# A change to a kernel

A Trainium2 kernel in Tile for eight cores. Each change is traced through the code before it is run; then its result is given, and at the end why.

## The inputs

From the reference program:

~~~python
kernel_name = 'mk_adaln_d1_jaxref_r8_2581e8'
~~~

The reference program's inputs, by name, type and shape, before any split over the cores:

~~~text
L0_attn_x: bfloat16 [16, 512, 128]
L0_attn_Wq: bfloat16 [128, 128]
L0_attn_bq: bfloat16 [128]
L0_attn_Wk: bfloat16 [128, 128]
L0_attn_bk: bfloat16 [128]
L0_attn_Wv: bfloat16 [128, 128]
L0_attn_bv: bfloat16 [128]
L0_attn_Wo: bfloat16 [128, 128]
L0_attn_bo: bfloat16 [128]
L0_attn_ln_g: bfloat16 [128]
L0_attn_ln_b: bfloat16 [128]
L0_ffn_router_w: bfloat16 [128, 8]
L0_ffn_w_in: bfloat16 [8, 128, 128]
L0_ffn_b_in: bfloat16 [8, 128]
L0_ffn_w_out: bfloat16 [8, 128, 128]
L0_ffn_b_out: bfloat16 [8, 128]
L0_c: bfloat16 [16, 128]
L0_wmod: bfloat16 [128, 768]
~~~

## The kernel

This version passes the check below. Lines that stand in the diff are not repeated here, as marked.

~~~python
import concourse.bass as bass
import concourse.tile as tile
from concourse import mybir
from concourse.libnrt import (
    PhysicalAddress,
    get_dma_mask_from_physical,
    logical_to_physical_core_id,
)
F32 = mybir.dt.float32
BF16 = mybir.dt.bfloat16
ACT = mybir.ActivationFunctionType
ALU = mybir.AluOpType
AX = mybir.AxisListType
ENG = mybir.EngineType
N_CORES = 8
S = 2
P = 128
J = 4
JH = 2
C = 128
H = 16
D = 8
E = 8
T = J * P
EPS = 1e-5
def input_shard_spec():
    mesh = ("core_a", "core_b", "hbm")
    return {"L0_attn_x": (mesh, None, None), "L0_c": (mesh, None)}
def kernel(tc, ins, outs):
    nc = tc.nc
    out = outs[0]
    pe, act, dve, pool_e, sp = nc.tensor, nc.scalar, nc.vector, nc.gpsimd, nc.sync
    with (
# ... lines 34 to 47 stand in the diff
        w_out = sb.tile([P, E, C], BF16, name="w_out")
# ... lines 49 to 113 stand in the diff
            for j in range(J):
                dve.bn_stats(out=st[:, j, :], in_=x_sb[:, s, j, :])
            for j in range(J):
# ... lines 117 to 142 stand in the diff
                          start=part == 0, stop=part == 1)
        modc = sb.tile([P, 5, S], F32, name="modc")
# ... lines 145 to 158 stand in the diff
            dve.tensor_scalar(out=gs[:], in0=ga_c, scalar1=0.0, scalar2=2.0, op0=ALU.is_ge, op1=ALU.mult)
# ... lines 160 to 190 stand in the diff
                              rhs=wmod[:, 5 * C :], start=part == 0, stop=part == 1)
            sgn = sb.tile([P, S, C], F32, name="sgn")
            dve.tensor_scalar(out=sgn[:], in0=gb_ps[:], scalar1=0.0, scalar2=0.5, op0=ALU.is_ge, op1=ALU.subtract)
            grow = sb.tile([P, S, C], F32, name="grow")
            act.activation(out=grow[:], in_=gb_ps[:], func=ACT.Abs, scale=2.0)
            dve.scalar_tensor_tensor(out=grow[:], in0=grow[:], scalar=0.5, in1=sgn[:], op0=ALU.max, op1=ALU.mult)
            wo_s = sb.tile([P, S, E, C], BF16, name="wo_s")
            for s in range(S):
# ... lines 199 to 358 stand in the diff
        dst = out.rearrange("(r s) (p h j) c -> s h p r j c", s=S, h=2, j=JH)
        pieces = [(s, h) for s in range(S) for h in range(2)]
        with tc.collective(replica_groups=[list(range(N_CORES))], shared_outs=[land[:]], sems=len(pieces)) as cc:
            for arm in tc.SwitchCoreId([ENG.Pool, ENG.SP], n=128):
                me = arm.logical % N_CORES
                if me == 0:
                    cc.wait_entry_barrier(synchronizes=[])
                    for i, (s, h) in enumerate(pieces):
                        total = 0
                        for r in range(1, N_CORES):
                            src_phys = logical_to_physical_core_id(arm.logical + r)
                            total += bin(get_dma_mask_from_physical(src_phys, arm.pa.phys)).count("1")
                        sp.dma_start(out=dst[s, h][:, 0], in_=y_sb[s][h][:])
                        zone = land[:, 1:, s, h * JH : (h + 1) * JH, :]
                        cc.wait_inc(cc.sems[i], total, acquire=[zone])
                        sp.dma_start(out=dst[s, h][:, 1:], in_=zone)
                else:
                    root = PhysicalAddress.from_phys(logical_to_physical_core_id(arm.logical - me))
                    mask_e = get_dma_mask_from_physical(arm.pa.phys, root.phys)
                    for i, (s, h) in enumerate(pieces):
                        cc.remote_dma(land[:, me, s, h * JH : (h + 1) * JH, :], y_sb[s][h][:],
                                      remote_sem=cc.sems[i], pid=root.pnc, routing_id=root.rid,
                                      dma_engine_mask=mask_e)
~~~

## The check

Each version is built for the chip and then run in the instruction-level simulator with its race detector on. The run must end, and the outputs must be finite and agree with the reference within bounds. A version can fail by a data race, a semaphore race, a deadlock, NaN or inf, wrong values, a read of memory that it has not written, or a refusal by the build. The simulator fills memory that was never written with NaN and refuses most reads of bytes that still belong to an earlier tile. Tile gives a tile its slot at its first write; tiles of one tag take their slots in the order in which the code first writes them, while other ready work may be reordered; a deadlock over slots is found when the kernel is built.

## Change 1, to the kernel above

~~~diff
--- before.py
+++ after.py
@@ -34,14 +34,15 @@
         tc.tile_pool(name="sb", bufs=1) as sb,
         tc.tile_pool(name="work", bufs=2) as wk,
         tc.tile_pool(name="hbuf", bufs=4) as hb,
-        tc.psum_pool(name="ps", bufs=8) as ps,
+        tc.psum_pool(name="ps", bufs=1) as ps,
     ):
-        def bank(name, shape=(P, 512), dt=F32):
-            return ps.tile(list(shape), dt, name=name, tag="bank")
+        def bank(s, i, name, shape=(P, 512), dt=F32):
+            return ps.tile(list(shape), dt, name=name, tag=f"bank{s}{i}")
         act.preload_act_table_set("natural_log_exp_and_others")
         x_sb = sb.tile([P, S, J, C], BF16, name="x_sb")
         wnat = sb.tile([P, 4, C], BF16, name="wnat")
-        rows = sb.tile([16, C], BF16, name="rows")
+        colb = sb.tile([P, 16], BF16, name="colb")
+        cT = sb.tile([P, S], BF16, name="cT")
         wmod = sb.tile([P, 6 * C], BF16, name="wmod")
         rw = sb.tile([P, E], BF16, name="rw")
         w_in = sb.tile([P, E, C], BF16, name="w_in")
@@ -49,65 +50,66 @@
         b_out = sb.tile([E, C], BF16, name="b_out")
         land = sb.tile([P, N_CORES, S, J, C], BF16, name="land")
         x_in = ins["L0_attn_x"]
-        def row(n):
-            return ins[n].rearrange("(o c) -> o c", o=1)
+        def col(n):
+            return ins[n].rearrange("(c o) -> c o", o=1)
+        act.dma_start(out=cT[:], in_=ins["L0_c"].rearrange("s c -> c s"))
         sp.dma_start(out=x_sb[:, 0], in_=x_in[0].rearrange("(p j) c -> p j c", j=J))
-        act.dma_start(out=rows[8:10, :], in_=ins["L0_c"][:, :])
-        sp.dma_start(out=rows[0:8, :], in_=ins["L0_ffn_b_in"][:, :])
-        act.dma_start(out=rows[10:11, :], in_=row("L0_attn_ln_g"))
-        sp.dma_start(out=rows[11:12, :], in_=row("L0_attn_ln_b"))
-        act.dma_start(out=rows[12:13, :], in_=row("L0_attn_bq"))
-        sp.dma_start(out=rows[13:14, :], in_=row("L0_attn_bv"))
-        act.dma_start(out=rows[14:15, :], in_=row("L0_attn_bo"))
+        act.dma_start(out=wmod[:], in_=ins["L0_wmod"][:, :])
         sp.dma_start(out=wnat[:, 0, :], in_=ins["L0_attn_Wk"][:, :])
-        act.dma_start(out=wmod[:], in_=ins["L0_wmod"][:, :])
+        sp.dma_start(out=wnat[:, 1, :], in_=ins["L0_attn_Wq"][:, :])
         sp.dma_start(out=x_sb[:, 1], in_=x_in[1].rearrange("(p j) c -> p j c", j=J))
-        act.dma_start(out=wnat[:, 1, :], in_=ins["L0_attn_Wq"][:, :])
         sp.dma_start(out=wnat[:, 2, :], in_=ins["L0_attn_Wv"][:, :])
-        act.dma_start(out=wnat[:, 3, :], in_=ins["L0_attn_Wo"][:, :])
+        sp.dma_start(out=colb[:, 12:13], in_=col("L0_attn_bq"))
+        sp.dma_start(out=colb[:, 13:14], in_=col("L0_attn_bv"))
+        sp.dma_start(out=wnat[:, 3, :], in_=ins["L0_attn_Wo"][:, :])
+        sp.dma_start(out=colb[:, 10:11], in_=col("L0_attn_ln_g"))
+        sp.dma_start(out=colb[:, 11:12], in_=col("L0_attn_ln_b"))
+        sp.dma_start(out=colb[:, 14:15], in_=col("L0_attn_bo"))
+        sp.dma_start(out=w_out[:], in_=ins["L0_ffn_w_out"].rearrange("e h d -> h e d"))
         sp.dma_start(out=w_in[:], in_=ins["L0_ffn_w_in"].rearrange("e d h -> d e h"))
         sp.dma_start(out=rw[:], in_=ins["L0_ffn_router_w"][:, :])
-        act.dma_start(out=w_out[:], in_=ins["L0_ffn_w_out"].rearrange("e h d -> h e d"))
+        sp.dma_start(out=colb[:, 0:8], in_=ins["L0_ffn_b_in"].rearrange("e h -> h e"))
         sp.dma_start(out=b_out[:], in_=ins["L0_ffn_b_out"][:, :])
         ci = sb.tile([P, 2, P], BF16, name="ci")
         cmat, ident = ci[:, 0, :], ci[:, 1, :]
-        pool_e.memset(ident, 1.0)
+        eps = sb.tile([P, 1], F32, name="eps")
+        inv_c = sb.tile([P, P], BF16, name="inv_c")
+        headones = sb.tile([P, H], BF16, name="headones")
+        spread = sb.tile([P, J, H, D], BF16, name="spread")
+        dve.memset(ident, 1.0)
+        dve.memset(eps[:], EPS)
+        dve.memset(headones[:], 1.0)
+        dve.memset(spread[:], 1.0)
+        dve.memset(inv_c[:], 1.0 / C)
+        nqm, gates, vs = [], [], []
+        for s in range(S):
+            nqm.append(sb.tile([P, P], BF16, name=f"nqm{s}"))
+            dve.memset(nqm[s][:, J * H :], 0.0)
+            vs.append(sb.tile([P, J, C + 1], BF16, name=f"v{s}"))
+            dve.memset(vs[s][:, :, C : C + 1], 1.0)
+        inv_blk = sb.tile([P, J, P], BF16, name="inv_blk")
+        dve.memset(inv_blk[:], 0.0)
+        for j in range(J):
+            dve.memset(inv_blk[:, j, 32 * j : 32 * j + 32], 1.0 / C)
+        hsel = sb.tile([P, J, 2, J, H], BF16, name="hsel")
+        dve.memset(hsel[:], 0.0)
+        zeros = sb.tile([P, P], BF16, name="zeros")
+        dve.memset(zeros[:], 0.0)
+        for s in range(S):
+            gates.append(sb.tile([P, J, P], BF16, name=f"gates{s}"))
+            dve.memset(gates[s][:], 0.0)
+        bo_s = sb.tile([P, S, C], BF16, name="bo_s")
+        dve.memset(bo_s[:], 0.0)
         pool_e.affine_select(out=ident, in_=ident, pattern=[[-1, P]], compare_op=ALU.is_equal,
                              fill=0.0, base=0, channel_multiplier=1)
-        eps = sb.tile([P, 1], F32, name="eps")
-        pool_e.memset(eps[:], EPS)
-        headones = sb.tile([P, H], BF16, name="headones")
-        pool_e.memset(headones[:], 1.0)
         pool_e.affine_select(out=headones[:], in_=headones[:], pattern=[[-D, H]], compare_op=ALU.is_ge,
                              fill=0.0, base=0, channel_multiplier=1)
         pool_e.affine_select(out=headones[:], in_=headones[:], pattern=[[D, H]], compare_op=ALU.is_ge,
                              fill=0.0, base=D - 1, channel_multiplier=-1)
-        mask = sb.tile([P, H, D], BF16, name="mask")
-        pool_e.tensor_copy(out=mask[:], in_=headones[:].unsqueeze(2).to_broadcast([P, H, D]))
-        maskf = mask[:].rearrange("p h d -> p (h d)")
-        spread = sb.tile([P, J, H, D], BF16, name="spread")
-        pool_e.memset(spread[:], 1.0)
-        pool_e.affine_select(out=spread[:], in_=spread[:], pattern=[[-H, J], [-1, H], [0, D]],
-                             compare_op=ALU.is_equal, fill=0.0, base=0, channel_multiplier=1)
-        nqm, gates, vs = [], [], []
-        for s in range(S):
-            nqm.append(sb.tile([P, P], BF16, name=f"nqm{s}"))
-            pool_e.memset(nqm[s][:, J * H :], 0.0)
-            vs.append(sb.tile([P, J, C + 1], BF16, name=f"v{s}"))
-            pool_e.memset(vs[s][:, :, C : C + 1], 1.0)
-        inv_c = sb.tile([P, P], BF16, name="inv_c")
-        pool_e.memset(inv_c[:], 1.0 / C)
-        pool_e.tensor_tensor(out=cmat, in0=ident, in1=inv_c[:], op=ALU.subtract)
-        zeros = sb.tile([P, P], BF16, name="zeros")
-        pool_e.memset(zeros[:], 0.0)
-        for s in range(S):
-            gates.append(sb.tile([P, J, P], BF16, name=f"gates{s}"))
-            pool_e.memset(gates[s][:], 0.0)
-        bo_s = sb.tile([P, S, C], BF16, name="bo_s")
-        pool_e.memset(bo_s[:], 0.0)
         ident4 = ident.unsqueeze(1).to_broadcast([P, J, P])
         xn = [sb.tile([P, J, C], BF16, name=f"xn{s}") for s in range(S)]
-        def norm1(s):
+        ln1 = [None] * S
+        def stats1(s):
             st = wk.tile([P, J, 6], F32, name="st")
             mv = wk.tile([P, J, 2], F32, name="mv")
             rstd = wk.tile([P, J], F32, name="rstd")
@@ -117,26 +119,23 @@
                 dve.bn_aggr(out=mv[:, j, :], in_=st[:, j, :])
             act.activation(out=rstd[:], in_=mv[:, :, 1], func=ACT.Ln, bias=eps[:])
             act.activation(out=rstd[:], in_=rstd[:], func=ACT.Exp, scale=-0.5)
-            for j in range(J):
-                dve.tensor_scalar(out=xn[s][:, j, :], in0=x_sb[:, s, j, :], scalar1=mv[:, j, 0:1],
-                                  scalar2=rstd[:, j : j + 1], op0=ALU.subtract, op1=ALU.mult)
-        norm1(0)
-        col_ps = bank("col_ps", (P, 16), BF16)
-        pe.transpose(col_ps[:, 0:15], rows[0:15, :], ident[0:15, 0:15])
-        cols = sb.tile([P, 16], F32, name="cols")
-        dve.tensor_copy(out=cols[:, 0:15], in_=col_ps[:, 0:15])
-        b_in_c, c_c, g_c, lb_c, bq_c = cols[:, 0:8], cols[:, 8:10], cols[:, 10:11], cols[:, 11:12], cols[:, 12:13]
+            ln1[s] = (mv, rstd)
+        def norm1(s, j, eng):
+            mv, rstd = ln1[s]
+            eng.tensor_scalar(out=xn[s][:, j, :], in0=x_sb[:, s, j, :], scalar1=mv[:, j, 0:1],
+                              scalar2=rstd[:, j : j + 1], op0=ALU.subtract, op1=ALU.mult)
+        stats1(0)
         cm = sb.tile([P, S], F32, name="cm")
-        dve.tensor_scalar(out=cm[:], in0=c_c, scalar1=-80.0, scalar2=None, op0=ALU.max)
+        dve.tensor_scalar(out=cm[:], in0=cT[:], scalar1=-80.0, scalar2=None, op0=ALU.max)
         act.activation(out=cm[:], in_=cm[:], func=ACT.Exp, scale=-1.0)
         dve.tensor_scalar(out=cm[:], in0=cm[:], scalar1=1.0, scalar2=None, op0=ALU.add)
         dve.reciprocal(out=cm[:], in_=cm[:])
         sil = sb.tile([P, S], F32, name="sil")
-        dve.tensor_tensor(out=sil[:], in0=cm[:], in1=c_c, op=ALU.mult)
+        dve.tensor_tensor(out=sil[:], in0=cm[:], in1=cT[:], op=ALU.mult)
         sc = sb.tile([P, 2, S], BF16, name="sc")
         dve.tensor_copy(out=sc[:, 0, :], in_=sil[:])
         dve.tensor_tensor(out=sc[:, 1, :], in0=sil[:], in1=sc[:, 0, :], op=ALU.subtract)
-        mod_ps = bank("mod_ps", (P, 5, S))
+        mod_ps = bank(1, 3, "mod_ps", (P, 5, S))
         for blk in range(5):
             for part in range(2):
                 pe.matmul(mod_ps[:, blk, :], lhsT=wmod[:, blk * C : (blk + 1) * C], rhs=sc[:, part, :],
@@ -145,14 +144,34 @@
         dve.tensor_copy(out=modc[:], in_=mod_ps[:])
         dve.tensor_scalar(out=modc[:, 1::3, :], in0=modc[:, 1::3, :], scalar1=1.0, scalar2=None, op0=ALU.add)
         sa_c, ca_c, ga_c, sb_c, cb_c = (modc[:, i, :] for i in range(5))
-        wT_ps = bank("wT_ps", (P, 4, C), BF16)
+        for j in range(J):
+            norm1(0, j, pool_e if j == 3 else dve)
+        wT_ps = bank(1, 2, "wT_ps", (P, 4, C), BF16)
         for i in range(3):
             pe.transpose(wT_ps[:, i, :], wnat[:, i, :], ident)
         wT = sb.tile([P, 4, C], BF16, name="wT")
         act.copy(out=wT[:, 0:3, :], in_=wT_ps[:, 0:3, :])
         WK, WQ, WV, WO = (wT[:, i, :] for i in range(4))
-        norm1(1)
-        def late_prep():
+        cols = sb.tile([P, 16], F32, name="cols")
+        dve.tensor_copy(out=cols[:, 8:15], in_=colb[:, 8:15])
+        g_c, lb_c, bq_c = cols[:, 10:11], cols[:, 11:12], cols[:, 12:13]
+        stats1(1)
+        for j in range(J):
+            norm1(1, j, pool_e if j >= 2 else dve)
+        pool_e.affine_select(out=spread[:], in_=spread[:], pattern=[[-H, J], [-1, H], [0, D]],
+                             compare_op=ALU.is_equal, fill=0.0, base=0, channel_multiplier=1)
+        mask = sb.tile([P, H, D], BF16, name="mask")
+        pool_e.tensor_copy(out=mask[:], in_=headones[:].unsqueeze(2).to_broadcast([P, H, D]))
+        maskf = mask[:].rearrange("p h d -> p (h d)")
+        for j in range(J):
+            pool_e.tensor_copy(out=hsel[:, j, :, j, :], in_=headones[:].unsqueeze(1).to_broadcast([P, 2, H]))
+        pool_e.tensor_tensor(out=cmat, in0=ident, in1=inv_c[:], op=ALU.subtract)
+        bv_ps = bank(1, 1, "bv_ps", (P, C))
+        pe.matmul(bv_ps[:], lhsT=colb[:, 13:14].to_broadcast([P, P]), rhs=ident, start=True, stop=True)
+        bvm = sb.tile([P, C], F32, name="bvm")
+        dve.tensor_tensor(out=bvm[:], in0=maskf, in1=bv_ps[:], op=ALU.mult)
+        prep = {}
+        def prep_wo():
             gt = sb.tile([P, S], F32, name="gt")
             dve.scalar_tensor_tensor(out=gt[:], in0=ga_c, scalar=-1.0, in1=ga_c, op0=ALU.mult, op1=ALU.max)
             gs = sb.tile([P, S], F32, name="gs")
@@ -160,31 +179,42 @@
             dve.tensor_scalar(out=gt[:], in0=gt[:], scalar1=0.25, scalar2=None, op0=ALU.max)
             gac = sb.tile([P, S], F32, name="gac")
             dve.scalar_tensor_tensor(out=gac[:], in0=gs[:], scalar=-1.0, in1=gt[:], op0=ALU.add, op1=ALU.mult)
-            pe.transpose(wT_ps[:, 3, :], wnat[:, 3, :], ident)
-            act.copy(out=WO, in_=wT_ps[:, 3, :])
+            prep["gac"] = gac
             wog = sb.tile([P, S, C], BF16, name="wog")
             wo2 = sb.tile([P, S, 2, C], BF16, name="wo2")
-            wo2_ps = bank("wo2_ps", (P, S, 2, C))
+            rhsM = sb.tile([P, S, 3, C], BF16, name="rhsM")
+            wo2_ps = bank(1, 0, "wo2_ps", (P, S, 2, C))
             for s in range(S):
                 pool_e.tensor_scalar(out=wog[:, s, :], in0=wnat[:, 3, :], scalar1=gac[:, s : s + 1], scalar2=None,
                                      op0=ALU.mult)
+                pool_e.tensor_copy(out=rhsM[:, s, 0, :], in_=cmat)
                 pe.matmul(wo2_ps[:, s].rearrange("p a c -> p (a c)"), lhsT=wog[:, s, :],
                           rhs=ci[:].rearrange("p a c -> p (a c)"), start=True, stop=True)
             act.activation(out=wo2[:], in_=wo2_ps[:], func=ACT.Copy, scale=g_c)
-            lb_bf = sb.tile([P, 1], BF16, name="lb_bf")
-            dve.tensor_copy(out=lb_bf[:], in_=lb_c)
-            bp_ps = bank("bp_ps", (P, 1))
-            pe.matmul(bp_ps[:], lhsT=WO, rhs=lb_bf[:], start=True, stop=True)
+            wo3_ps = bank(1, 1, "wo3_ps", (P, S, 2, C))
+            pe.matmul(wo3_ps[:].rearrange("p s a c -> p (s a c)"), lhsT=cmat,
+                      rhs=wo2[:].rearrange("p s a c -> p (s a c)"), start=True, stop=True)
+            act.copy(out=rhsM[:, :, 1:3, :], in_=wo3_ps[:])
+            prep["rhsM"] = rhsM
+        def prep_x():
+            gac = prep["gac"]
+            woT_ps = bank(1, 2, "woT_ps", (P, C), BF16)
+            pe.transpose(woT_ps[:], wnat[:, 3, :], ident)
+            act.copy(out=WO, in_=woT_ps[:])
+            bp_ps = bank(1, 3, "bp_ps", (P, 1))
+            pe.matmul(bp_ps[:], lhsT=WO, rhs=colb[:, 11:12], start=True, stop=True)
             bp = sb.tile([P, S], F32, name="bp")
             dve.scalar_tensor_tensor(out=bp[:], in0=cols[:, 14:15].to_broadcast([P, S]), scalar=bp_ps[:], in1=gac[:],
                                      op0=ALU.add, op1=ALU.mult)
-            xbT = sb.tile([P, S, J, P], BF16, name="xbT")
-            for s in range(S):
-                xt_ps = bank("xt_ps", (P, J, P), BF16)
-                for j in range(J):
-                    pe.transpose(xt_ps[:, j, :], x_sb[:, s, j, :], ident)
-                dve.tensor_scalar(out=xbT[:, s], in0=xt_ps[:], scalar1=bp[:, s : s + 1], scalar2=None, op0=ALU.add)
-            gb_ps = bank("gb_ps", (P, S, C))
+            prep["bp"] = bp
+            prep["xbT"] = sb.tile([P, S, J, P], BF16, name="xbT")
+        def prep_xbT(s):
+            xt_ps = bank(s, 3, "xt_ps", (P, J, P), BF16)
+            for j in range(J):
+                pe.transpose(xt_ps[:, j, :], x_sb[:, s, j, :], ident)
+            act.activation(out=prep["xbT"][:, s], in_=xt_ps[:], func=ACT.Identity, bias=prep["bp"][:, s : s + 1])
+        def prep_ffn():
+            gb_ps = bank(1, 1, "gb_ps", (P, S, C))
             for s in range(S):
                 for part in range(2):
                     pe.matmul(gb_ps[:, s, :], lhsT=sc[:, part, s : s + 1].to_broadcast([P, P]),
@@ -199,160 +229,211 @@
                 pool_e.tensor_tensor(out=wo_s[:, s], in0=w_out[:],
                                      in1=grow[:, s : s + 1, :].to_broadcast([P, E, C]), op=ALU.mult)
                 pool_e.tensor_tensor(out=bo_s[0:E, s, :], in0=b_out[:], in1=grow[0:E, s, :], op=ALU.mult)
+            prep["wo_s"] = wo_s
             sbb = sb.tile([P, S], BF16, name="sbb")
             dve.tensor_copy(out=sbb[:], in_=sb_c)
-            bi_ps = bank("bi_ps", (P, E, S))
+            bi_ps = bank(1, 2, "bi_ps", (P, E, S))
             for e in range(E):
                 pe.matmul(bi_ps[:, e, :], lhsT=w_in[:, e, :], rhs=sbb[:], start=True, stop=True)
             b_in_s = sb.tile([P, E, S], F32, name="b_in_s")
-            dve.tensor_tensor(out=b_in_s[:], in0=bi_ps[:], in1=b_in_c.unsqueeze(2).to_broadcast([P, E, S]), op=ALU.add)
-            return wo2, xbT, wo_s, sbb, b_in_s
-        bv_ps = bank("bv_ps", (P, C))
-        pe.matmul(bv_ps[:], lhsT=ident[0:15, 13:14].to_broadcast([15, P]), rhs=rows[0:15, :], start=True, stop=True)
-        bvm = sb.tile([P, C], F32, name="bvm")
-        dve.tensor_tensor(out=bvm[:], in0=maskf, in1=bv_ps[:], op=ALU.mult)
-        onT = [sb.tile([P, J, P], BF16, name=f"onT{s}") for s in range(S)]
+            dve.tensor_tensor(out=b_in_s[:], in0=bi_ps[:], in1=colb[:, 0:8].unsqueeze(2).to_broadcast([P, E, S]), op=ALU.add)
+            prep["sbb"], prep["b_in_s"] = sbb, b_in_s
+        eqr = [sb.tile([P, J, P], BF16, name=f"eqr{s}") for s in range(S)]
+        mst = [sb.tile([P, 3, C], BF16, name=f"mst{s}") for s in range(S)]
         h2T = [sb.tile([P, J, P], BF16, name=f"h2T{s}") for s in range(S)]
+        gT = [sb.tile([P, J, P], BF16, name=f"gT{s}") for s in range(S)]
+        g_sb = [sb.tile([P, E, T], BF16, name=f"g_sb{s}") for s in range(S)]
         y_sb = [[sb.tile([P, JH, C], BF16, name=f"y{s}_{h}") for h in range(2)] for s in range(S)]
-        hT = [None] * S
-        eqT = [None] * S
-        ek = [None] * S
-        def qkv(s):
-            t_ps = bank("t_ps", (P, J, P), BF16)
+        n_ps_gates = [3, 0]
+        lasts = [None] * S
+        def flat(ap):
+            return ap.rearrange("p j t -> p (j t)")
+        def rstd_rows(s, cen_ps, i_var, i_r):
+            sq = wk.tile([P, J, P], BF16, name="sq")
+            act.activation(out=flat(sq[:]), in_=cen_ps[:], func=ACT.Square)
+            var_ps = bank(s, i_var, "var_ps", (P, P))
+            for j in range(J):
+                pe.matmul(var_ps[:], lhsT=inv_blk[:, j, :], rhs=sq[:, j, :], start=j == 0, stop=j == J - 1)
+            yield
+            lv = wk.tile([P, P], F32, name="lv")
+            act.activation(out=lv[:], in_=var_ps[:], func=ACT.Ln, bias=eps[:])
+            r = wk.tile([P, P], BF16, name="r")
+            act.activation(out=r[:], in_=lv[:], func=ACT.Exp, scale=-0.5)
+            r_ps = bank(s, i_r, "r_ps", (P, J, P))
+            for j in range(J):
+                pe.matmul(r_ps[:, j, :], lhsT=ident[:, 32 * j : 32 * j + 1].to_broadcast([P, P]), rhs=r[:],
+                          start=True, stop=True)
+            yield r_ps
+        def chain(s):
+            t_ps = bank(s, 0, "t_ps", (P, J, P), BF16)
             for j in range(J):
                 pe.transpose(t_ps[:, j, :], xn[s][:, j, :], ident)
-            hT[s] = wk.tile([P, J, P], BF16, name="hT")
-            act.activation(out=hT[s][:], in_=t_ps[:], func=ACT.Identity, bias=sa_c[:, s : s + 1], scale=ca_c[:, s : s + 1])
-            kT_ps = bank("kT_ps")
-            pe.matmul(kT_ps[:], lhsT=WK, rhs=hT[s][:], start=True, stop=True)
+            hT = wk.tile([P, J, P], BF16, name="hT")
+            act.activation(out=hT[:], in_=t_ps[:], func=ACT.Identity, bias=sa_c[:, s : s + 1], scale=ca_c[:, s : s + 1])
+            yield
+            q_ps = bank(s, 2, "q_ps")
+            pe.matmul(q_ps[:], lhsT=colb[:, 12:13].to_broadcast([P, P]), rhs=ident4, start=True, stop=False)
+            kT_ps = bank(s, 1, "kT_ps")
+            pe.matmul(kT_ps[:], lhsT=WK, rhs=hT[:], start=True, stop=True)
+            for j in range(J):
+                pe.matmul(q_ps[:, j * C : (j + 1) * C], lhsT=hT[:, j, :], rhs=WQ, start=False, stop=j == J - 1)
             nkm = wk.tile([P, 1], BF16, name="nkm")
             dve.tensor_reduce(out=nkm[:], in_=kT_ps[:], axis=AX.X, op=ALU.max, negate=True)
-            q_ps = bank("q_ps")
-            pe.matmul(q_ps[:], lhsT=ident[0:15, 12:13].to_broadcast([15, P]),
-                      rhs=rows[0:15, :].unsqueeze(1).to_broadcast([15, J, C]), start=True, stop=False)
-            for j in range(J):
-                pe.matmul(q_ps[:, j * C : (j + 1) * C], lhsT=hT[s][:, j, :], rhs=WQ, start=False, stop=j == J - 1)
             dve.tensor_reduce(out=nqm[s][:, 0 : J * H], in_=q_ps[:].rearrange("p (g d) -> p g d", d=D), axis=AX.X,
                               op=ALU.max, negate=True)
-            v_ps = bank("v_ps")
-            for j in range(J):
-                pe.matmul(v_ps[:, j * C : (j + 1) * C], lhsT=hT[s][:, j, :], rhs=WV, start=True, stop=True)
+            v_ps = bank(s, 3, "v_ps")
+            for j in range(J):
+                pe.matmul(v_ps[:, j * C : (j + 1) * C], lhsT=hT[:, j, :], rhs=WV, start=True, stop=True)
             act.copy(out=vs[s][:, :, 0:C], in_=v_ps[:].rearrange("p (j c) -> p j c", j=J))
-            k_ps = bank("k_ps")
-            pe.matmul(k_ps[:], lhsT=nkm[:].to_broadcast([P, P]), rhs=ident4, start=True, stop=False)
-            for j in range(J):
-                pe.matmul(k_ps[:, j * C : (j + 1) * C], lhsT=hT[s][:, j, :], rhs=WK, start=False, stop=j == J - 1)
-            ek[s] = wk.tile([P, J, C], BF16, name="ek")
-            act.activation(out=ek[s][:], in_=k_ps[:], func=ACT.Exp)
-            qT_ps = bank("qT_ps")
-            pe.matmul(qT_ps[:], lhsT=WQ, rhs=hT[s][:], start=True, stop=False)
-            nqT_ps = bank("nqT_ps", (P, P), BF16)
+            yield
+            k_ps = bank(s, 0, "k_ps")
+            for j in range(J):
+                pe.matmul(k_ps[:, j * C : (j + 1) * C], lhsT=hT[:, j, :], rhs=WK, start=True, stop=False)
+            pe.matmul(k_ps[:], lhsT=nkm[:].to_broadcast([P, P]), rhs=ident4, start=False, stop=True)
+            ek = wk.tile([P, J, C], BF16, name="ek")
+            act.activation(out=ek[:], in_=k_ps[:], func=ACT.Exp)
+            qT_ps = bank(s, 1, "qT_ps")
+            pe.matmul(qT_ps[:], lhsT=WQ, rhs=hT[:], start=True, stop=False)
+            nqT_ps = bank(s, 2, "nqT_ps", (P, P), BF16)
             pe.transpose(nqT_ps[:], nqm[s][:], ident)
             nqT = wk.tile([P, P], BF16, name="nqT")
             dve.tensor_copy(out=nqT[:], in_=nqT_ps[:])
             for j in range(J):
                 pe.matmul(qT_ps[:, j * P : (j + 1) * P], lhsT=spread[:, j].rearrange("k h d -> k (h d)"), rhs=nqT[:],
                           start=False, stop=j == J - 1)
-            eqT[s] = wk.tile([P, J, P], BF16, name="eqT")
-            act.activation(out=eqT[s][:], in_=qT_ps[:], func=ACT.Exp, bias=bq_c)
-        def rstd_rows(cen_ps, name):
-            sq = wk.tile([P, T], BF16, name="sq")
-            act.activation(out=sq[:], in_=cen_ps[:], func=ACT.Square)
-            var_ps = bank("var_ps")
-            pe.matmul(var_ps[:], lhsT=inv_c[:], rhs=sq[:], start=True, stop=True)
-            r = wk.tile([P, T], F32, name="r")
-            act.activation(out=r[:], in_=var_ps[:], func=ACT.Ln, bias=eps[:])
-            act.activation(out=r[:], in_=r[:], func=ACT.Exp, scale=-0.5)
-            return r
-        def attend(s):
-            st_ps = bank("st_ps", (P, C + 1))
-            for j in range(J):
-                pe.matmul(st_ps[:], lhsT=ek[s][:, j, :], rhs=vs[s][:, j, :], start=j == 0, stop=j == J - 1)
+            yield
+            eqT = wk.tile([P, J, P], BF16, name="eqT")
+            act.activation(out=eqT[:], in_=qT_ps[:], func=ACT.Exp, bias=bq_c)
+            st_ps = bank(s, 3, "st_ps", (P, C + 1))
+            for j in range(J):
+                pe.matmul(st_ps[:], lhsT=ek[:, j, :], rhs=vs[s][:, j, :], start=j == 0, stop=j == J - 1)
             rk = wk.tile([P, 1], F32, name="rk")
             dve.reciprocal(out=rk[:], in_=st_ps[:, C : C + 1])
             stt = wk.tile([P, C], F32, name="stt")
             dve.scalar_tensor_tensor(out=stt[:], in0=st_ps[:, 0:C], scalar=rk[:], in1=maskf, op0=ALU.mult, op1=ALU.mult)
             state = wk.tile([P, C], BF16, name="state")
             dve.tensor_tensor(out=state[:], in0=stt[:], in1=bvm[:], op=ALU.add)
-            den_ps = bank("den_ps")
-            pe.matmul(den_ps[:], lhsT=maskf, rhs=eqT[s][:], start=True, stop=True)
-            rden = wk.tile([P, T], F32, name="rden")
-            act.activation(out=rden[:], in_=den_ps[:], func=ACT.Ln)
-            act.activation(out=rden[:], in_=rden[:], func=ACT.Exp, scale=-1.0)
-            o_ps = bank("o_ps")
-            pe.matmul(o_ps[:], lhsT=state[:], rhs=eqT[s][:], start=True, stop=True)
-            oT = wk.tile([P, T], BF16, name="oT")
-            dve.tensor_tensor(out=oT[:], in0=o_ps[:], in1=rden[:], op=ALU.mult)
-            oc_ps = bank("oc_ps")
-            pe.matmul(oc_ps[:], lhsT=cmat, rhs=oT[:], start=True, stop=True)
-            r = rstd_rows(oc_ps, "o")
-            dve.tensor_tensor(out=onT[s][:].rearrange("p j t -> p (j t)"), in0=oc_ps[:], in1=r[:], op=ALU.mult)
-        def route(s):
-            xc_ps = bank("xc_ps")
-            pe.matmul(xc_ps[:], lhsT=cmat, rhs=xbT[:, s], start=True, stop=False)
-            pe.matmul(xc_ps[:], lhsT=wo2[:, s, 0, :], rhs=onT[s][:], start=False, stop=True)
-            r = rstd_rows(xc_ps, "x")
-            dve.scalar_tensor_tensor(out=h2T[s][:].rearrange("p j t -> p (j t)"), in0=xc_ps[:], scalar=cb_c[:, s : s + 1],
-                                     in1=r[:], op0=ALU.mult, op1=ALU.mult)
-            l_ps = bank("l_ps", (P, J, E))
-            pe.matmul(l_ps[:], lhsT=sbb[:, s : s + 1].to_broadcast([P, P]),
+            yield
+            den_ps = bank(s, 2, "den_ps", (P, P))
+            for j in range(J):
+                pe.matmul(den_ps[:], lhsT=hsel[:, j].rearrange("p a j h -> p (a j h)"), rhs=eqT[:, j, :],
+                          start=j == 0, stop=j == J - 1)
+            ld = wk.tile([P, P], F32, name="ld")
+            act.activation(out=ld[:], in_=den_ps[:], func=ACT.Ln)
+            rd = wk.tile([P, P], BF16, name="rd")
+            act.activation(out=rd[:], in_=ld[:], func=ACT.Exp, scale=-1.0)
+            sT_ps = bank(s, 3, "sT_ps", (P, C), BF16)
+            pe.transpose(sT_ps[:], state[:], ident)
+            sT = wk.tile([P, C], BF16, name="sT")
+            dve.tensor_copy(out=sT[:], in_=sT_ps[:])
+            yield
+            rd_ps = bank(s, 0, "rd_ps", (P, J, P))
+            for j in range(J):
+                pe.matmul(rd_ps[:, j, :], lhsT=spread[:, j].rearrange("k h d -> k (h d)"), rhs=rd[:], start=True, stop=True)
+            m_ps = bank(s, 1, "m_ps", (P, 3 * C))
+            pe.matmul(m_ps[:], lhsT=sT[:], rhs=prep["rhsM"][:, s].rearrange("p a c -> p (a c)"), start=True, stop=True)
+            act.copy(out=mst[s][:].rearrange("p a c -> p (a c)"), in_=m_ps[:])
+            eqn = wk.tile([P, J, P], BF16, name="eqn")
+            dve.tensor_tensor(out=eqn[:], in0=eqT[:], in1=rd_ps[:], op=ALU.mult)
+            yield
+            oc_ps = bank(s, 2, "oc_ps")
+            pe.matmul(oc_ps[:], lhsT=mst[s][:, 0, :], rhs=eqn[:], start=True, stop=True)
+            for r_ps in rstd_rows(s, oc_ps, 3, 0):
+                yield
+            dve.tensor_tensor(out=eqr[s][:], in0=eqn[:], in1=r_ps[:], op=ALU.mult)
+            xc_ps = bank(s, 1, "xc_ps")
+            pe.matmul(xc_ps[:], lhsT=cmat, rhs=prep["xbT"][:, s], start=True, stop=False)
+            pe.matmul(xc_ps[:], lhsT=mst[s][:, 1, :], rhs=eqr[s][:], start=False, stop=True)
+            yield
+            first = True
+            for r_ps in rstd_rows(s, xc_ps, 3, 0):
+                if first:
+                    xc = wk.tile([P, J, P], BF16, name="xc")
+                    act.activation(out=flat(xc[:]), in_=xc_ps[:], func=ACT.Copy, scale=cb_c[:, s : s + 1])
+                    first = False
+                yield
+            dve.tensor_tensor(out=h2T[s][:], in0=xc[:], in1=r_ps[:], op=ALU.mult)
+            l_ps = bank(s, 2, "l_ps", (P, J, E))
+            pe.matmul(l_ps[:], lhsT=prep["sbb"][:, s : s + 1].to_broadcast([P, P]),
                       rhs=rw[:].unsqueeze(1).to_broadcast([P, J, E]), start=True, stop=False)
             for j in range(J):
                 pe.matmul(l_ps[:, j, :], lhsT=h2T[s][:, j, :], rhs=rw[:], start=False, stop=j == J - 1)
+            yield
             top = wk.tile([P, J, 8], F32, name="top")
             for j in range(J):
                 dve.max(out=top[:, j, :], in_=l_ps[:, j, :])
             d = wk.tile([P, J, E], F32, name="d")
             dve.tensor_tensor(out=d[:], in0=l_ps[:], in1=top[:, :, 0:1].to_broadcast([P, J, E]), op=ALU.subtract)
+            ex = wk.tile([P, J, E], F32, name="ex")
+            lasts[s] = act.activation(out=ex[:], in_=d[:], func=ACT.Exp)
             sel = wk.tile([P, J, E], F32, name="sel")
             dve.tensor_tensor(out=sel[:], in0=l_ps[:], in1=top[:, :, 1:2].to_broadcast([P, J, E]), op=ALU.is_ge)
-            ex = wk.tile([P, J, E], F32, name="ex")
-            last = act.activation(out=ex[:], in_=d[:], func=ACT.Exp)
+            yield
             sm = wk.tile([P, J], F32, name="sm")
             dve.tensor_reduce(out=sm[:], in_=ex[:], axis=AX.X, op=ALU.add)
+            dve.tensor_tensor(out=sel[:], in0=sel[:], in1=ex[:], op=ALU.mult)
             rs = wk.tile([P, J], F32, name="rs")
             dve.reciprocal(out=rs[:], in_=sm[:])
-            dve.tensor_tensor(out=sel[:], in0=sel[:], in1=ex[:], op=ALU.mult)
             dve.tensor_tensor(out=gates[s][:, :, 0:E], in0=sel[:], in1=rs[:].unsqueeze(2).to_broadcast([P, J, E]),
                               op=ALU.mult)
-            return last
-        first_gelu = []
+            gT_ps = bank(s, 2, "gT_ps", (P, J, P), BF16)
+            for j in range(J):
+                pe.transpose(gT_ps[:, j, :], gates[s][:, j, :], ident)
+            dve.tensor_copy(out=gT[s][:], in_=gT_ps[:])
+            for e in range(n_ps_gates[s], E):
+                sp.dma_start(out=g_sb[s][:, e, :], in_=flat(gT[s][e : e + 1]).unsqueeze(1).to_broadcast([1, P, T]))
+            yield
+        gelus = []
         def moe(s):
-            gT_ps = bank("gT_ps", (P, J, P), BF16)
-            for j in range(J):
-                pe.transpose(gT_ps[:, j, :], gates[s][:, j, :], ident)
-            gT = wk.tile([P, J, P], BF16, name="gT")
-            dve.tensor_copy(out=gT[:], in_=gT_ps[:])
-            y_ps = bank("y_ps", (P, J, C))
+            xbT, wo_s, b_in_s = prep["xbT"], prep["wo_s"], prep["b_in_s"]
+            y_ps = bank(s, 3, "y_ps", (P, J, C))
             pe.matmul(y_ps[:], lhsT=zeros[:], rhs=ident4, start=True, stop=False)
             for j in range(J):
                 pe.matmul(y_ps[:, j, :], lhsT=xbT[:, s, j, :], rhs=ident, start=False, stop=False)
-                pe.matmul(y_ps[:, j, :], lhsT=onT[s][:, j, :], rhs=wo2[:, s, 1, :], start=False, stop=False)
-                pe.matmul(y_ps[:, j, :], lhsT=gT[:, j, :], rhs=bo_s[:, s, :], start=False, stop=False)
+                pe.matmul(y_ps[:, j, :], lhsT=eqr[s][:, j, :], rhs=mst[s][:, 2, :], start=False, stop=False)
+                pe.matmul(y_ps[:, j, :], lhsT=gT[s][:, j, :], rhs=bo_s[:, s, :], start=False, stop=False)
+            hs = {}
+            def hidden(e):
+                if e < E:
+                    h_ps = bank(s, e % 2, "h_ps")
+                    pe.matmul(h_ps[:], lhsT=w_in[:, e, :], rhs=h2T[s][:], start=True, stop=True)
+                    hs[e] = h_ps
+            hidden(0)
+            hidden(1)
             for e in range(E):
-                h_ps = bank("h_ps")
-                pe.matmul(h_ps[:], lhsT=w_in[:, e, :], rhs=h2T[s][:], start=True, stop=True)
-                g_ps = bank("g_ps")
-                pe.matmul(g_ps[:], lhsT=ident[:, e : e + 1].to_broadcast([P, P]), rhs=gT[:], start=True, stop=True)
-                h = hb.tile([P, T], BF16, name="h")
-                ge = act.activation(out=h[:], in_=h_ps[:], func=ACT.Gelu_apprx_tanh, bias=b_in_s[:, e, s : s + 1])
-                first_gelu.append(ge)
+                h = hb.tile([P, J, P], BF16, name="h")
+                ge = act.activation(out=flat(h[:]), in_=hs[e][:], func=ACT.Gelu_apprx_tanh, bias=b_in_s[:, e, s : s + 1])
+                gelus.append(ge)
                 hg = hb.tile([P, J, P], BF16, name="hg")
-                dve.tensor_tensor(out=hg[:].rearrange("p j t -> p (j t)"), in0=h[:], in1=g_ps[:], op=ALU.mult)
+                if e < n_ps_gates[s]:
+                    g_ps = bank(s, 2, "g_ps")
+                    pe.matmul(g_ps[:], lhsT=ident[:, e : e + 1].to_broadcast([P, P]), rhs=gT[s][:], start=True, stop=True)
+                    dve.tensor_tensor(out=flat(hg[:]), in0=flat(h[:]), in1=g_ps[:], op=ALU.mult)
+                else:
+                    dve.tensor_tensor(out=flat(hg[:]), in0=flat(h[:]), in1=g_sb[s][:, e, :], op=ALU.mult)
+                hidden(e + 2)
                 for j in range(J):
                     pe.matmul(y_ps[:, j, :], lhsT=hg[:, j, :], rhs=wo_s[:, s, e, :], start=False,
                               stop=e == E - 1 and j == J - 1)
+                yield
             act.copy(out=y_sb[s][0][:], in_=y_ps[:, 0:JH, :])
             dve.tensor_copy(out=y_sb[s][1][:], in_=y_ps[:, JH:, :])
+            yield
+        extra = {1: prep_wo, 3: prep_x, 4: lambda: prep_xbT(0), 5: prep_ffn, 6: lambda: prep_xbT(1)}
+        chains = [chain(0), chain(1)]
+        live = [True, True]
+        k = 0
+        while any(live):
+            for s in range(S):
+                if live[s] and k >= s:
+                    live[s] = next(chains[s], "end") != "end"
+                if s == 0 and k in extra:
+                    extra[k]()
+            k += 1
         for s in range(S):
-            qkv(s)
-        wo2, xbT, wo_s, sbb, b_in_s = late_prep()
-        for s in range(S):
-            attend(s)
-        lasts = [route(s) for s in range(S)]
-        for s in range(S):
-            moe(s)
-        for ge in first_gelu:
+            for _ in moe(s):
+                pass
+        for ge in gelus:
             tc.add_manual_dep(ge.ins, lasts[-1].ins.name,
                               mybir.DependencyInfo(mybir.DependencyClass.NoSync, mybir.DependencyReason.DATA),
                               reason="one table switch")
~~~

### Trace

1. Hunks in order.
 - Pool: `ps` goes from `bufs=8` with one tag to `bufs=1` with tags `bank{s}{i}`; `rows` gives way to `colb` [P,16] and `cT` [P,S].
 - Loads: bias rows become column loads into `colb`; queues change.
 - Constants: memsets move to `dve`; `inv_blk` and `hsel` are new.
 - LN1: split into `stats1` and `norm1(s, j, eng)`. `col_ps` goes; `cols[:, 8:15]` is copied from `colb`.
 - Prep: split into `prep_wo`, `prep_x`, `prep_xbT`, `prep_ffn`, with `rhsM` and `wo3_ps` new.
 - Main body: generator `chain(s)` with fixed banks. `k_ps` is reordered; `den_ps`, `rd_ps`, `m_ps` and the rstd path change.
 - MoE: gates come partly through PSUM and partly through the DMA-filled `g_sb`; a driver loop interleaves the chains.

2. Bank count. s is 0 or 1 and i is 0 to 3, so there are eight tags of one slot each. The largest tiles, `[P,512]` F32 and `wo3_ps` [P,2,2,128] F32, take 2048 bytes. Eight banks of 2 KiB fill PSUM exactly. Closed.

3. Slot order: can a `bank` tile wait on a later one?
 - Bank 12 takes wT_ps, q_ps(1) at k=2, woT_ps at k=3, nqT_ps(1) at k=3, bi_ps at k=5, then den_ps(1). Every reader of each stands before the next write, for example `act.copy(out=WO, in_=woT_ps[:])`.
 - Bank 13 takes mod_ps, v_ps(1), bp_ps, st_ps(1), sT_ps(1), xt_ps at k=6, var_ps(1) at k=7, later y_ps, again with readers first.
 - Bank 11 takes bv_ps, wo3_ps (k=1), kT_ps(1) (k=2), qT_ps(1) (k=3, read in the next stage at k=4), gb_ps (k=5), m_ps(1) (k=6).
 - Bank 10 takes wo2_ps at k=1, then t_ps(1).
 - In `moe`, `hidden(e + 2)` follows the Gelu that reads `hs[e]`.
No cycle appears.

4. Are the `prep` entries present when used? Chain 0 reads `prep["rhsM"]` at k=5, and prep_wo ran at k=1. It reads `prep["xbT"]` at k=8, filled at k=4, and `prep["sbb"]` at k=11, written at k=5. Chain 1 runs one k later, and its xbT is written at k=6. After the `for r_ps in rstd_rows` loop, `r_ps` holds the second yield, which is the tile. Closed.

5. Who writes `colb`, column by column?
 - 0:8 comes from `L0_ffn_b_in`.
 - 10:11 comes from ln_g, 11:12 from ln_b, 12:13 from bq, 13:14 from bv, 14:15 from bo.
 - Columns 8 and 9 have no writer. In the old `rows` layout they held `L0_c` (`rows[8:10, :]`); that load now goes to `cT`.
 - No memset names `colb`: the list covers ident, eps, headones, spread, inv_c, nqm, vs, inv_blk, hsel, zeros, gates and bo_s.
Does anything read columns 8 and 9? Yes: `dve.tensor_copy(out=cols[:, 8:15], in_=colb[:, 8:15])`. It takes seven columns, of which 8 and 9 were never written, on all 128 partitions. The diff and its context show every line that names `colb`, so no unseen writer remains.

6. Does that read reach the result? `cols` is used at 10:11, 11:12, 12:13 and 14:15 only, so the NaN in `cols[:, 8:10]` is dead. The read itself still happens, on every core and every schedule, and the check counts a read of never-written memory as a failure. Dependence tracking cannot help, since no write exists to wait for.

7. New constants.
 - `inv_blk[:, j, 32j:32j+32]` is 1/C, so `var_ps` rows 32j to 32j+31 hold the variance of block j; `ident[:, 32 * j : 32 * j + 1]` picks row 32j back.
 - `hsel` is zeroed, then its diagonal j blocks are filled; output rows 64 to 127 duplicate rows 0 to 63, so Ln sees no zero. `spread` selects row 16j+h, inside 0 to 63.
Closed.

8. Accumulation in `k_ps`. The new order is `pe.matmul(k_ps[:, j * C : (j + 1) * C], ..., start=True, stop=False)` for j = 0 to 3, then a full-bank matmul with `start=False`.
 - The Trainium skill (PSUM) says a first_mm matmul clears written bits over the whole 2 KiB bank in the quadrants it writes.
 - j=0 sets bits 0:128, j=1 clears them and sets 128:256, and so on. After j=3 only 384:512 are set.
 - The closing matmul of `nkm` therefore overwrites 0:384 with the negated maximum and adds only in 384:512.
 - `ek` for three of the four token blocks is then exp(-max), with no key in it.
This is a second fault: on a chip, finite, wrong attention weights. The old code opened the group once over the full bank.

9. Other groups. `q_ps`, `xc_ps`, `l_ps` and `y_ps` open once over all columns. In `mod_ps` and `gb_ps` each column group finishes both parts before the next start, and the data stays. `rd_ps` and `r_ps` are single matmuls per block. `qT_ps` opens full width before the `spread` adds. Closed.

10. Engines. The Pool operations (`norm1`, `wog`, `rhsM`, `hsel`, `wo_s`) touch SBUF only. `bp_ps` as a DVE scalar and every PSUM read stay on `dve` or `act`. The column loads have 2-byte runs, which are slow; the Trainium skill describes such access as one descriptor per element, not as illegal. `g_sb` is loaded on SP after `gT[s]`, from one partition repeated in a later dimension with step 0, a source broadcast, which may repeat. The landing code is unchanged.

11. Weighing. Two faults are certain on every schedule. The copy of `colb[:, 8:15]` comes in the early setup, before any `chain` stage, while the `k_ps` error stands in `chain`. The unwritten read is thus met first. The fill being NaN, it could be reported as NaN on the way, but its cause is a read of bytes nobody wrote. Were that dead read tolerated, the fault from step 8 would remain.

Verdict before the run: it reads memory that it has not written, or goes out of bounds (chance of passing: 3 in 100).

### Result

The version read memory that it had not written, or went out of bounds.

~~~text
concourse.bass_interp.WorkerFailure: Worker process crashed during simulation: 1 (exit code 1), 2 (exit code 1), 3 (exit code 1), 4 (exit code 1), 5 (exit code 1), 6 (exit code 1), 7 (exit code 1), 8 (exit code 1)
Worker 1 raised RuntimeError: Attempt to read data for sbuf tensor colb_109 (id: 8) accessed memory that's partially uninitialized
(The other workers' errors are in this exception's `raised`, and on stderr.)
~~~

## Trying a fix

Step 5: the message's `colb` (worker 1 shown; 1 to 8 crashed) is the source of `cols[:, 8:15]`, "partially uninitialized" being columns 8 and 9. Copying 10:15 suffices. Step 8's `k_ps` fault is mended too, by one opening matmul of zeros as `y_ps` has.

~~~diff
--- before.py
+++ after.py
@@ -154,5 +154,5 @@
         WK, WQ, WV, WO = (wT[:, i, :] for i in range(4))
         cols = sb.tile([P, 16], F32, name="cols")
-        dve.tensor_copy(out=cols[:, 8:15], in_=colb[:, 8:15])
+        dve.tensor_copy(out=cols[:, 10:15], in_=colb[:, 10:15])
         g_c, lb_c, bq_c = cols[:, 10:11], cols[:, 11:12], cols[:, 12:13]
         stats1(1)
@@ -288,6 +288,7 @@
             yield
             k_ps = bank(s, 0, "k_ps")
-            for j in range(J):
-                pe.matmul(k_ps[:, j * C : (j + 1) * C], lhsT=hT[:, j, :], rhs=WK, start=True, stop=False)
+            pe.matmul(k_ps[:], lhsT=zeros[:], rhs=ident4, start=True, stop=False)
+            for j in range(J):
+                pe.matmul(k_ps[:, j * C : (j + 1) * C], lhsT=hT[:, j, :], rhs=WK, start=False, stop=False)
             pe.matmul(k_ps[:], lhsT=nkm[:].to_broadcast([P, P]), rhs=ident4, start=False, stop=True)
             ek = wk.tile([P, J, C], BF16, name="ek")
~~~

All five copied columns have a load, and every later use of `cols` lies within them. In `k_ps` the zero matmul sets the bits of all 512 columns, so the four key products and the negated maximum all add. `zeros` is filled in the setup, and no tile or slot is added. The remaining risk is a fault that the early crash hid, such as in the `g_sb` broadcast or the new bank order; both traced as sound. Chance of passing: 84 in 100.

The patched version passed the check.

The run confirms that the two hunks together are enough: the version passed the simulator's check and was not run on a chip. The copy of `10:15` removes the unwritten read, and the `k_ps` hunk cures the accumulation, but no run tested either alone. Only one zero matmul per chain is added; keys still precede the maximum. A memset of `colb[:, 8:10]` would have served the read equally.

## Why change 1 failed

The rule that decides the case comes from the stated check and the message: a `tensor_copy`'s read of memory that the version has not written fails, even if the value is never used. Before the change, `rows[8:10, :]` was filled from `L0_c`, so the columns copied into `cols` all had a writer. On a chip the read would put leftover bytes into `cols[:, 8:10]`, which nothing reads, so for this fault only the checker objects.

The first run stopped before any comparison of values, so the `k_ps` fault rests on the code and on the Trainium skill (PSUM). A first_mm matmul clears the written bits of its whole bank in the quadrants it writes, and a later matmul without the flag overwrites where a bit is clear. On a chip that would give wrong numbers without an error. Before the change the `nkm` matmul opened `k_ps` once over its full width.

The trace in hindsight. The forecast was right. Step 5 decided it, by listing the writers of `colb` column by column; step 6 showed that the copied values are dead.

Step 3 gives the order "Bank 13 takes mod_ps, v_ps(1), bp_ps". In the driver loop chain 1 writes `v_ps` at k=2 and `prep_x` writes `bp_ps` at k=3, which agrees; `st_ps`, `sT_ps`, `xt_ps` follow at k=4, 5, 6, so the order holds.

The result settles the doubt of step 11: the dead read was reported as a read, not as NaN. Step 8 is settled by no run, since the first stopped earlier and the patched version no longer has that fault. The pass of the patched version bears out the steps that found no other failure, among them steps 3, 4, 7 and 9.

To carry over. When a packed tile loses one of its loads to a new tile, compare every remaining slice read of it, column by column, with the loads and other writes that still fill it, even where the copied values are never used.
